# A change to a kernel

A Trainium2 kernel in raw Bass for eight cores. Each change is traced through the code before it is run; then its result is given, and at the end why.

## The inputs

From the reference program:

~~~python
kernel_name = 'mk_seq_preln_d1_jaxref_2048_846929'
def setup_inputs(seed: int = 0):
    np.random.seed(seed)
    _w = jnp.asarray
    def _L0_attn_setup():
        import jax, jax.numpy as jnp
        import numpy as np
        B, T, D, S = (4, 4096, 2048, 2048)
        EPS = 1e-05
        def _rmsnorm(x, w, eps):
            var = jnp.mean(jnp.square(x), axis=-1, keepdims=True)
            return x * jax.lax.rsqrt(var + eps) * w
        def _linear_scan(f, z):
            def step(h, fz):
                f_t, z_t = fz
                h = f_t * h + z_t
                return (h, h)
            h0 = jnp.zeros((f.shape[0], f.shape[2]), dtype=f.dtype)
            fT = jnp.swapaxes(f, 0, 1)
            zT = jnp.swapaxes(z, 0, 1)
            _, hs = jax.lax.scan(step, h0, (fT, zT))
            return jnp.swapaxes(hs, 0, 1)
        key = jax.random.key(seed)
        ks = jax.random.split(key, 10)
        sd = 1.0 / np.sqrt(D)
        ss = 1.0 / np.sqrt(S)
        return {'x': jax.random.normal(ks[0], (B, T, D), dtype=jnp.float32), 'rms_w': jnp.ones((D,), dtype=jnp.float32), 'Wf_w': jax.random.uniform(ks[1], (S, D), minval=-sd, maxval=sd, dtype=jnp.float32), 'Wf_b': jax.random.uniform(ks[2], (S,), minval=-sd, maxval=sd, dtype=jnp.float32), 'Wzg_w': jax.random.uniform(ks[3], (S, D), minval=-sd, maxval=sd, dtype=jnp.float32), 'Wz_w': jax.random.uniform(ks[4], (S, D), minval=-sd, maxval=sd, dtype=jnp.float32), 'Wga_w': jax.random.uniform(ks[5], (S, D), minval=-sd, maxval=sd, dtype=jnp.float32), 'Wgb_w': jax.random.uniform(ks[6], (S, D), minval=-sd, maxval=sd, dtype=jnp.float32), 'Wout_w': jax.random.uniform(ks[7], (D, S), minval=-ss, maxval=ss, dtype=jnp.float32), 'Wout_b': jax.random.uniform(ks[8], (D,), minval=-ss, maxval=ss, dtype=jnp.float32)}
    _L0_attn_in = _L0_attn_setup()
    def _L0_ffn_setup():
        import jax, jax.numpy as jnp
        import numpy as np
        TOPK = 2
        key = jax.random.key(seed)
        ks = jax.random.split(key, 6)
        B, T, H, S, r, ad = (2, 4096, 2048, 32, 16, 32)
        h = jax.random.normal(ks[0], (B, T, H), dtype=jnp.float32)
        Wr = jax.random.normal(ks[1], (S, H), dtype=jnp.float32) * 0.02
        U = jax.random.normal(ks[2], (S, H, r), dtype=jnp.float32) * 0.02
        V = jax.random.normal(ks[3], (S, r, H), dtype=jnp.float32) * 0.02
        attr = jax.random.normal(ks[4], (S, ad), dtype=jnp.float32) * 0.02
        Wa = jax.random.normal(ks[5], (1, ad), dtype=jnp.float32) * 0.02
        return {'h': h, 'Wr': Wr, 'U': U, 'V': V, 'attr': attr, 'Wa': Wa}
    _L0_ffn_in = _L0_ffn_setup()
    _d = {
        "L0_attn_x": _L0_attn_in["x"],
        "L0_attn_rms_w": _L0_attn_in["rms_w"],
        "L0_attn_Wf_w": _L0_attn_in["Wf_w"],
        "L0_attn_Wf_b": _L0_attn_in["Wf_b"],
        "L0_attn_Wzg_w": _L0_attn_in["Wzg_w"],
        "L0_attn_Wz_w": _L0_attn_in["Wz_w"],
        "L0_attn_Wga_w": _L0_attn_in["Wga_w"],
        "L0_attn_Wgb_w": _L0_attn_in["Wgb_w"],
        "L0_attn_Wout_w": _L0_attn_in["Wout_w"],
        "L0_attn_Wout_b": _L0_attn_in["Wout_b"],
        "L0_ffn_Wr": _L0_ffn_in["Wr"],
        "L0_ffn_U": _L0_ffn_in["U"],
        "L0_ffn_V": _L0_ffn_in["V"],
        "L0_ffn_attr": _L0_ffn_in["attr"],
        "L0_ffn_Wa": _L0_ffn_in["Wa"],
    }
    _x0 = _d["L0_attn_x"]
    _d["L0_attn_x"] = jax.random.normal(jax.random.fold_in(jax.random.key(seed), 1), (8, 2048, 2048), dtype=_x0.dtype)
    del _x0
    return _d
~~~

## The kernel

This version passes the check below. Parts that the changes do not touch are left out, as marked.

~~~python
import numpy as np
from contextlib import ExitStack
import concourse.bass as bass
import concourse.mybir as mybir
from concourse.bass_utils import run_bass_kernel_spmd
F32 = mybir.dt.float32
BF16 = mybir.dt.bfloat16
AF = mybir.ActivationFunctionType
ALU = mybir.AluOpType
AX = mybir.AxisListType
EPS = 1e-5
D = T = S = 2048
NE, R, AD = 32, 16, 32
KD = 16
NC = 16
NJ = 8
H = 512
GA, GB, ZG, Z, F = range(5)
A11, S3, A12, A22, S1, S2, S4 = range(7)
B11, T4, B21, B22, T1, T2, T3 = range(7)
BANK_A, BANK_D, BANK_B, BANK_C = range(4)
PRODUCTS = (("P1", A11, B11, BANK_A), ("P6", S2, T2, BANK_D), ("P7", S3, T3, BANK_B),
# ... lines 23 to 45 stand in the diff
        self.n = 0
        self.table = {}
    def mark(self, *key):
        self.n += self.step
        self.table[key] = self.n
        return self.step
    def at(self, *key):
        return self.known[key] if self.known else self.step
def build_program():
    return emit_program(emit_program({})[1])[0]
def emit_program(tables):
    nc = bass.Bass("TRN2", target_bir_lowering=False)
    x_h = nc.dram_tensor("x", [T, D], F32, kind="ExternalInput")
    wp_h = nc.dram_tensor("wp", [5 * NJ * 128, 4096], F32, kind="ExternalInput")
    wo_h = nc.dram_tensor("wo", [4 * 128, KD * 512], F32, kind="ExternalInput")
    u_h = nc.dram_tensor("u", [128, KD * 512], F32, kind="ExternalInput")
    v_h = nc.dram_tensor("v", [128, 4 * D], F32, kind="ExternalInput")
    wr_h = nc.dram_tensor("wr", [128, KD * NE], F32, kind="ExternalInput")
    rmsw_h = nc.dram_tensor("rmsw", [128, KD], F32, kind="ExternalInput")
    wfb_h = nc.dram_tensor("wfb", [128, KD], F32, kind="ExternalInput")
    woutb_h = nc.dram_tensor("woutb", [1, D], F32, kind="ExternalInput")
    attrt_h = nc.dram_tensor("attrt", [AD, NE], F32, kind="ExternalInput")
    wat_h = nc.dram_tensor("wat", [AD, 128], F32, kind="ExternalInput")
    id_h = nc.dram_tensor("idm", [128, 128], F32, kind="ExternalInput")
    out_h = nc.dram_tensor("out", [T, D], F32, kind="ExternalOutput")
    wob_h = nc.dram_tensor("wob", [4 * 128, KD * 512], BF16, kind="Internal")
    ub_h = nc.dram_tensor("ub", [128, KD * 512], BF16, kind="Internal")
# ... lines 73 to 75 left out
    E = es.enter_context
    aop = E(nc.sbuf_tensor("aop", [128, 2 * 7 * 8 * H], BF16))
    wset = E(nc.sbuf_tensor("wset", [128, 3 * 7 * 1024], BF16))
    cu = E(nc.sbuf_tensor("cu", [128, 6 * H], F32))
    sg = E(nc.sbuf_tensor("sg", [128, 2 * 2 * 1024], BF16))
    og = E(nc.sbuf_tensor("og", [128, 2 * 2 * 1024], BF16))
    zb = E(nc.sbuf_tensor("zb", [128, 2 * 2 * 1024], BF16))
    fh = E(nc.sbuf_tensor("fh", [128, 4 * 1024], BF16))
    idbf = E(nc.sbuf_tensor("idbf", [128, 128], BF16))
    rmsw = E(nc.sbuf_tensor("rmsw_s", [128, KD], F32))
    wfb = E(nc.sbuf_tensor("wfb_s", [128, KD], F32))
    wr_sb = E(nc.sbuf_tensor("wr_sb", [128, KD * NE], BF16))
    attrt = E(nc.sbuf_tensor("attrt_s", [AD, NE], F32))
    wat = E(nc.sbuf_tensor("wat_s", [AD, 128], F32))
# ... lines 90 to 92 left out
    lnp = E(nc.sbuf_tensor("lnp", [128, NC * 12], F32))
# ... lines 94 to 100 left out
    junk = E(nc.sbuf_tensor("junk", [128, 2 * NE], F32))
    ps = [E(nc.psum_tensor(f"ps{i}", [128, 512], F32)) for i in range(8)]
    def a_op(i, op):
        return aop[:, (i * 7 + op) * 8 * H:(i * 7 + op + 1) * 8 * H]
    def w_op(m, op):
        return wset[:, ((m % 3) * 7 + op) * 1024:((m % 3) * 7 + op + 1) * 1024]
    def c_u(g, k):
        return cu[:, ((g % 2) * 3 + k) * H:((g % 2) * 3 + k + 1) * H]
    def block_of(buf, i, q):
        off = (i * 2 + int(q[1]) - 1) * 1024 + (int(q[0]) - 1) * H
        return buf[:, off:off + H]
    def state_of(buf, i, b):
        return buf[:, (i * 2 + b) * 1024:(i * 2 + b + 1) * 1024]
# ... lines 114 to 120 stand in the diff
    wo_sb = [aop0[:, 0:8192], aop0[:, 8192:16384], aop0[:, 16384:24576], aop1[:, 0:8192]]
    u_sb = aop1[:, 8192:16384]
    v_sb = aop1[:, 16384:24576]
    h2t = [aop0[:, 24576:26624], aop0[:, 26624:28672]]
    x1 = [aop1[:, 24576:28672].bitcast(F32), cu[:, 0:2048], wset[:, 17408:21504].bitcast(F32),
          zb[:].bitcast(F32)]
    bout = sg[:].bitcast(F32)
# ... lines 128 to 132 left out
    psb = [p[:].bitcast(BF16) for p in ps]
    sc_ps = ps[7][:, 0:NE]
    gut_ps = psb[7][:, 512:1024]
    signals = {}
    def signal(name, step=1):
        signals[name] = Signal(E(nc.semaphore(name)), tables.get(name, {}), step)
        return signals[name]
# ... lines 140 to 146 stand in the diff
    wo_ld = [signal(f"wo_ld{n}", 16) for n in range(4)]
    uv_ld = [signal(f"uv_ld{n}", 16) for n in range(2)]
    b_ld = signal("b_ld", 16)
# ... lines 150 to 153 left out
    pe_tr = signal("pe_tr")
    pe_prod = signal("pe_prod")
    pe_wout = signal("pe_wout")
    pe_h2t = signal("pe_h2t")
    pe_route = signal("pe_route")
    pe_v = signal("pe_v")
# ... lines 160 to 166 stand in the diff
    act_bias = signal("act_bias")
    act_ln2 = signal("act_ln2")
    act_route = signal("act_route")
    dve_ln = signal("dve_ln")
    dve_ev = signal("dve_ev")
    dve_ssum = signal("dve_ssum")
    dve_tsum = signal("dve_tsum")
    dve_u = signal("dve_u")
    dve_gate = signal("dve_gate")
    dve_x1 = signal("dve_x1")
# ... lines 177 to 213 stand in the diff
                q = (m - 12) // 4
                e.dma_start(out=wob_h[q * 128:(q + 1) * 128, :], in_=wo_h[q * 128:(q + 1) * 128, :]
                            ).then_inc(cast_st.sem, cast_st.mark("wo", q))
            if m == 28:
                e.dma_start(out=ub_h[:, :], in_=u_h[:, :]).then_inc(cast_st.sem, cast_st.mark("u"))
            if m == 32:
# ... lines 220 to 233 stand in the diff
            for i in range(2):
                for b in range(2):
                    e.wait_ge(dve_gate.sem, dve_gate.at(j, i, "gated", b))
                    e.dma_start(out=gs_v[:, 4 * i:4 * i + 4, 2 * j + b, :],
                                in_=state_of(og, i, b).rearrange("p (q t) -> p q t", q=4)
                                ).then_inc(g_st[2 * i + b].sem, g_st[2 * i + b].mark(j))
        for b in range(2):
# ... lines 241 to 247 stand in the diff
        e.wait_ge(pe_prod.sem, pe_prod.at(NG - 1, "P3"))
        e.dma_start(out=wo_sb[3], in_=wob_h[384:512, :]).then_inc(wo_ld[3].sem, wo_ld[3].mark("all"))
        e.dma_start(out=u_sb, in_=ub_h[:, :]).then_inc(uv_ld[0].sem, uv_ld[0].mark("all"))
        e.wait_ge(dve_gate.sem, dve_gate.at(NJ - 1, 1, "gated", 1))
        load_x2(e, 1)
        load_g(e, 1)
        e.dma_start(out=v_sb, in_=vb_h[:, :]).then_inc(uv_ld[1].sem, uv_ld[1].mark("all"))
        for c in range(NC):
            if c + 2 < NC:
                e.wait_ge(dve_x1.sem, dve_x1.at(c, 3))
                load_x2(e, c + 2)
            if c % 2 == 1 and c // 2 + 2 < 8:
                e.wait_ge(pe_wout.sem, pe_wout.at(c, 3))
                if c == 3:
                    for b in range(2, 4):
                        e.wait_ge(g_st[b].sem, g_st[b].at(NJ - 2))
# ... lines 264 to 266 left out
        store_out(e, NC - 2)
        store_out(e, NC - 1)
        for c in range(NC - 4, NC):
            e.wait_ge(out_st[c % 4].sem, out_st[c % 4].at(c))
    def load_x2(e, c):
        e.dma_start(out=xin2[c % 2], in_=x_h[c * 128:(c + 1) * 128, :]
# ... lines 273 to 276 left out
    def store_out(e, c):
        e.wait_ge(dve_out.sem, dve_out.at(c, 3))
# ... lines 279 to 295 stand in the diff
            out = ps[4 * (g % 2) + bank][:]
            for kk in range(8):
                ins = e.matmul(out, w_op(m, wop)[:, kk * 128:(kk + 1) * 128],
                               a_op(i, op)[:, kk * H:(kk + 1) * H],
# ... lines 300 to 347 stand in the diff
                    e.wait_ge(dve_tsum.sem, dve_tsum.at(m, "T4"))
                    e.wait_ge(dve_u.sem, dve_u.at(g, "u3"))
                elif name == "P3":
                    if g in (0, 5):
# ... lines 352 to 365 stand in the diff
            if 2 <= c:
                e.wait_ge(dve_route.sem, dve_route.at(c - 2, "gu"))
                for k in range(4):
                    ins = e.transpose(gut_ps[:, k * 128:(k + 1) * 128],
                                      gu[c % 2][:, k * 128:(k + 1) * 128], idbf[:])
                ins.then_inc(pe_route.sem, pe_route.mark(c - 2, "gut"))
            wout(e, c, 1)
            if 2 <= c:
                if c == 2:
                    e.wait_ge(uv_ld[1].sem, uv_ld[1].at("all"))
                e.wait_ge(act_route.sem, act_route.at(c - 2, "gut"))
                for n in range(4):
                    if n == 3:
                        e.wait_ge(dve_out.sem, dve_out.at(c - 2, 0))
                    for k in range(4):
                        ins = e.matmul(ps[V_BANK[n]][:], gut[c % 2][:, k * 128:(k + 1) * 128],
                                       v_sb[:, k * D + n * 512:k * D + (n + 1) * 512],
                                       start=(k == 0), stop=(k == 3))
                    ins.then_inc(pe_v.sem, pe_v.mark(c - 2, n))
            if 1 <= c <= NC:
# ... lines 386 to 389 left out
                for k in range(KD):
                    if k == 8 and c >= 2:
                        e.wait_ge(dve_out.sem, dve_out.at(c - 2, 2))
                    ins = e.transpose(psb[4 + k // 8][:, (k % 8) * 128:(k % 8 + 1) * 128],
                                      h2[(c - 1) % 2][:, k * 128:(k + 1) * 128], idbf[:])
                ins.then_inc(pe_h2t.sem, pe_h2t.mark(c - 1))
            wout(e, c, 2)
            if 1 <= c <= NC:
                if c == 1:
                    e.wait_ge(uv_ld[0].sem, uv_ld[0].at("all"))
# ... lines 400 to 404 left out
                for k in range(KD):
                    ins = e.matmul(sc_ps, ht[:, k * 128:(k + 1) * 128], wr_sb[:, k * NE:(k + 1) * NE],
                                   start=(k == 0), stop=(k == KD - 1))
                ins.then_inc(pe_route.sem, pe_route.mark(c - 1, "sc"))
                for k in range(KD):
                    ins = e.matmul(ps[6][:], ht[:, k * 128:(k + 1) * 128], u_sb[:, k * 512:(k + 1) * 512],
                                   start=(k == 0), stop=(k == KD - 1))
                ins.then_inc(pe_route.sem, pe_route.mark(c - 1, "hu"))
            wout(e, c, 3)
    def wout(e, c, n):
        if c >= NC:
            return
        if c == 0:
            e.wait_ge(wo_ld[n].sem, wo_ld[n].at("all"))
# ... lines 419 to 422 left out
        for k in range(KD):
            if k == KD - 2 and n == 0 and c in (0, 8):
                e.wait_ge(dve_gate.sem, dve_gate.at(NJ - 1, c // 8, "gated", 1))
            if k < KD - 2:
                tokens = gt[:, k * 256 + (c % 2) * 128:k * 256 + (c % 2 + 1) * 128]
            else:
                tokens = state_of(og, c // 8, k - KD + 2)[:, (c % 8) * 128:(c % 8 + 1) * 128]
            ins = e.matmul(ps[n][:], tokens,
                           wo_sb[n][:, k * 512:(k + 1) * 512], start=False, stop=(k == KD - 1),
                           skip_group_check=True)
        ins.then_inc(pe_wout.sem, pe_wout.mark(c, n))
    def scalar_program(e):
        def scale_of(c):
            w = lnp[:, c * 12:(c + 1) * 12]
            e.wait_ge(dve_ln.sem, dve_ln.at("stat", c))
            e.activation(w[:, 4:6], w[:, 2:4], AF.Ln).then_inc(act_ln.sem, act_ln.mark("ln", c))
            e.wait_ge(act_ln.sem, act_ln.at("ln", c))
            e.activation(w[:, 6:8], w[:, 4:6], AF.Exp, scale=-0.5).then_inc(act_ln.sem, act_ln.mark("rs", c))
            e.wait_ge(act_ln.sem, act_ln.at("rs", c))
            e.activation(w[:, 9:11], w[:, 6:8], AF.Identity, scale=w[:, 11:12]
                         ).then_inc(act_ln.sem, act_ln.mark("shift", c))
# ... lines 444 to 450 stand in the diff
                             scale=rmsw[:, k:k + 1]).then_inc(act_ev.sem, act_ev.mark(c, k))
        def bias_of(c, n):
            if c > 0:
# ... lines 454 to 499 stand in the diff
            e.activation(c_u(g, 0), ps[4 * (g % 2) + BANK_A][:], AF.Identity).then_inc(act_c1.sem, act_c1.mark(g))
            if g == NG - 1:
                for n in range(3):
                    if n == 0:
                        e.wait_ge(cast_st.sem, cast_st.at("all"))
                        e.wait_ge(pe_prod.sem, pe_prod.at(NG - 2, "P3"))
# ... lines 506 to 525 stand in the diff
                    bias_of(0, n)
        for c in range(NC + 2):
            if 1 <= c <= NC:
# ... lines 529 to 532 left out
                e.activation(w[:, 4:5], w[:, 3:4], AF.Exp, scale=-0.5
                             ).then_inc(act_ln2.sem, act_ln2.mark("rs", c - 1))
                e.wait_ge(act_ln2.sem, act_ln2.at("rs", c - 1))
                e.activation(w[:, 5:6], w[:, 6:7], AF.Identity, scale=w[:, 4:5]
                             ).then_inc(act_ln2.sem, act_ln2.mark("shift", c - 1))
                e.wait_ge(act_ln2.sem, act_ln2.at("shift", c - 1))
                if c >= 3:
                    e.wait_ge(pe_h2t.sem, pe_h2t.at(c - 3))
                e.activation(h2[(c - 1) % 2][:, 0:1024], x1[(c - 1) % 4][:, 0:1024], AF.Identity,
                             bias=w[:, 5:6], scale=w[:, 4:5]).then_inc(act_ln2.sem, act_ln2.mark("h2", c - 1))
            if c >= 2:
                e.wait_ge(pe_route.sem, pe_route.at(c - 2, "gut"))
                e.activation(gut[c % 2], gut_ps, AF.Identity
                             ).then_inc(act_route.sem, act_route.mark(c - 2, "gut"))
            if 1 <= c < NC:
                bias_of(c, 3)
            if c + 1 < NC:
                bias_of(c + 1, 0)
                bias_of(c + 1, 1)
            if 1 <= c <= NC:
# ... lines 553 to 555 left out
                e.activation(h2t[(c - 1) % 2][:, 1024:2048], psb[5], AF.Identity
                             ).then_inc(act_ln2.sem, act_ln2.mark("h2t", c - 1))
            if c + 1 < NC:
                bias_of(c + 1, 2)
            if 1 <= c <= NC:
                r = rt[:, ((c - 1) % 2) * 16:((c - 1) % 2 + 1) * 16]
                e.wait_ge(dve_route.sem, dve_route.at(c - 1, "msk"))
                e.activation(pexp[:, ((c - 1) % 2) * NE:((c - 1) % 2 + 1) * NE], sc_ps, AF.Exp,
                             bias=r[:, 0:1], accum_out=r[:, 1:2]
                             ).then_inc(act_route.sem, act_route.mark(c - 1, "exp"))
    def vector_program(e):
# ... lines 567 to 574 stand in the diff
            e.wait_ge(dve_ln.sem, dve_ln.n)
            e.bn_aggr(w[:, 0:2], st).then_inc(dve_ln.sem, dve_ln.mark("aggr", c))
            e.wait_ge(dve_ln.sem, dve_ln.n)
            e.tensor_scalar(w[:, 3:4], w[:, 1:2], 1.0 + EPS, EPS * EPS, ALU.mult, ALU.add
                            ).then_inc(dve_ln.sem, dve_ln.mark("var", c))
            e.tensor_scalar_add(w[:, 2:3], w[:, 1:2], EPS).then_inc(dve_ln.sem, dve_ln.mark("var1", c))
# ... lines 581 to 598 stand in the diff
            e.tensor_tensor(a_op(i, S2), a_op(i, S1), a_op(i, A11), ALU.subtract
                            ).then_inc(dve_ssum.sem, dve_ssum.mark(i, "S2"))
            e.tensor_tensor(a_op(i, S3), a_op(i, A11), a_op(i, S3), ALU.subtract
                            ).then_inc(dve_ssum.sem, dve_ssum.mark(i, "S3"))
            e.wait_ge(dve_ssum.sem, dve_ssum.n)
            e.tensor_tensor(a_op(i, S4), a_op(i, A12), a_op(i, S2), ALU.subtract
                            ).then_inc(dve_ssum.sem, dve_ssum.mark(i, "S4"))
        def t_sums(m):
            e.wait_ge(w_ld[m % 3].sem, w_ld[m % 3].at(m))
            e.tensor_tensor(w_op(m, T1), w_op(m, T4), w_op(m, B11), ALU.subtract).then_inc(dve_tsum.sem, dve_tsum.mark(m, "T1"))
            e.tensor_tensor(w_op(m, T3), w_op(m, B22), w_op(m, T4), ALU.subtract).then_inc(dve_tsum.sem, dve_tsum.mark(m, "T3"))
            e.wait_ge(dve_tsum.sem, dve_tsum.n)
# ... lines 611 to 638 stand in the diff
                                 ).then_inc(dve_gate.sem, dve_gate.mark(j, i, "scan", b))
        def gated(j, i, b):
            e.wait_ge(dve_gate.sem, dve_gate.at(j, i, "scan", b))
            hb = fh[:, (2 + b) * 1024:(3 + b) * 1024]
            if i == 0:
# ... lines 644 to 672 stand in the diff
            e.wait_ge(pe_prod.sem, pe_prod.at(g, "P5"))
# ... lines 674 to 706 stand in the diff
        e.tensor_scalar_add(lnp3[:, :, 8:9], lnp3[:, :, 6:7], 1.0).then_inc(dve_ln.sem, dve_ln.mark("one"))
        scan(NJ - 1, 1, 1)
        gated(NJ - 1, 1, 0)
        gated(NJ - 1, 1, 1)
        e.wait_ge(dve_ln.sem, dve_ln.at("one"))
        for c in range(NC + 2):
            for n in range(4):
                if c < NC:
# ... lines 715 to 721 left out
                    e.scalar_tensor_tensor(x1[c % 4][:, cols], xin2[c % 2][:, cols],
                                           lnp[:, c * 12 + 8:c * 12 + 9], ps[n][:], ALU.mult, ALU.add
# ... lines 724 to 729 left out
                if n == 1 and 1 <= c <= NC:
                    h2t_half(e, c - 1)
                if n == 2 and 1 <= c <= NC:
                    route_head(e, c - 1)
                    route_tail(e, c - 1)
            if c < NC:
                norm2(e, c)
    def norm2(e, c):
# ... lines 738 to 746 left out
        e.wait_ge(act_ln2.sem, act_ln2.at("shift", c))
        if c >= 2:
            e.wait_ge(pe_h2t.sem, pe_h2t.at(c - 2))
        e.tensor_scalar(h2[c % 2][:, 1024:2048], x1[c % 4][:, 1024:2048], w[:, 4:5], w[:, 5:6],
                        ALU.mult, ALU.add).then_inc(dve_ln2.sem, dve_ln2.mark("h2", c))
    def h2t_half(e, c):
# ... lines 753 to 755 left out
        e.tensor_copy(h2t[c % 2][:, 0:1024], psb[4]).then_inc(dve_ln2.sem, dve_ln2.mark("h2t", c))
    def route_head(e, c):
# ... lines 758 to 760 left out
        e.wait_ge(pe_route.sem, pe_route.at(c, "sc"))
# ... lines 762 to 770 left out
    def route_tail(e, c):
        b = c % 2
        r = rt[:, b * 16:(b + 1) * 16]
        mk, px, gg, jk = (t[:, b * NE:(b + 1) * NE] for t in (msk, pexp, g0, junk))
        e.wait_ge(dve_route.sem, dve_route.n)
        e.wait_ge(act_route.sem, act_route.at(c, "exp"))
        e.scalar_tensor_tensor(gg, px, 1.0, mk, ALU.mult, ALU.mult, accum_out=r[:, 2:3]
                               ).then_inc(dve_route.sem, dve_route.mark(c, "g0"))
        e.wait_ge(dve_route.sem, dve_route.n)
        e.scalar_tensor_tensor(jk, gg, 1.0, awb[:], ALU.mult, ALU.mult, accum_out=r[:, 3:4]
                               ).then_inc(dve_route.sem, dve_route.mark(c, "gaw"))
        e.scalar_tensor_tensor(r[:, 4:5], r[:, 1:2], 1e-8, r[:, 2:3], ALU.mult, ALU.add
# ... lines 783 to 786 left out
        e.tensor_scalar(r[:, 6:7], r[:, 3:4], r[:, 5:6], 0.2, ALU.mult, ALU.mult
                        ).then_inc(dve_route.sem, dve_route.mark(c, "gate"))
        e.wait_ge(dve_route.sem, dve_route.n)
        e.tensor_scalar(r[:, 7:8], r[:, 6:7], 0.9, r[:, 5:6], ALU.add, ALU.mult
# ... lines 791 to 795 left out
        e.scalar_tensor_tensor(gu[b].rearrange("p (e r) -> p e r", r=R),
                               ps[6][:].rearrange("p (e r) -> p e r", r=R), r[:, 7:8],
                               gg.rearrange("p (e o) -> p e o", o=1).to_broadcast([128, NE, R]),
                               ALU.mult, ALU.mult).then_inc(dve_route.sem, dve_route.mark(c, "gu"))
    def add_v(e, c):
        for n in range(4):
            cols = slice(n * 512, (n + 1) * 512)
            e.wait_ge(pe_v.sem, pe_v.at(c, n))
            e.tensor_tensor(x1[c % 4][:, cols], x1[c % 4][:, cols], ps[V_BANK[n]][:], ALU.add
# ... lines 805 to 812 left out
def host_layouts(ins):
    order = ("Wga_w", "Wgb_w", "Wzg_w", "Wz_w", "Wf_w")
    f32 = lambda name: np.asarray(ins[name], dtype=np.float32)
    wp = np.empty((NJ, 5, 128, 2, 2, 8, 128), dtype=np.float32)
    for pr, name in enumerate(order):
# ... lines 818 to 826 left out
    rmsw = np.ascontiguousarray(f32("L0_attn_rms_w").reshape(KD, 128).T)
    wfb = np.ascontiguousarray(f32("L0_attn_Wf_b").reshape(KD, 128).T)
    woutb = np.ascontiguousarray(f32("L0_attn_Wout_b").reshape(1, D))
    attrt = np.ascontiguousarray(f32("L0_ffn_attr").T)
    wat = np.ascontiguousarray(np.broadcast_to(f32("L0_ffn_Wa").reshape(AD, 1), (AD, 128)))
    idm = np.eye(128, dtype=np.float32)
    return dict(wp=wp, wo=wo, u=u, v=v, wr=wr, rmsw=rmsw, wfb=wfb, woutb=woutb,
                attrt=attrt, wat=wat, idm=idm)
# ... lines 835 to 847 left out
~~~

## The check

Each version is built for the chip and then run in the instruction-level simulator with its race detector on. The run must end, and the outputs must be finite and agree with the reference within bounds. A version can fail by a data race, a semaphore race, a deadlock, NaN or inf, wrong values, a read of memory that it has not written, or a refusal by the build. The simulator fills memory that was never written with NaN and refuses most reads of bytes that still belong to an earlier tile. The race detector takes semaphore waits and drains, with what follows from them, as order. Queue order serves between TensorE's matmuls and transposes, except in the row-tile case below; on another engine it does not order a compute instruction's write after an earlier compute instruction's read, whatever the distance. It also counts as data races, when nothing orders them, two engines on one PSUM bank and 32-partition quadrant, reads included; two matmuls from different row tiles of one tiling mode into one bank and quadrant; and two Pool instructions in which different Q7 cores both read or both write the same 16 partitions, the cores being counted from each operand's start partition. A wait on an engine's compute instruction covers its earlier compute instructions. Most reads of SBUF or PSUM bytes last written under another tensor's name are refused, padding included.

## Change 1, to the kernel above

~~~diff
--- before.py
+++ after.py
@@ -23,23 +23,27 @@
             ("P5", S1, T1, BANK_C), ("P2", A12, B21, BANK_A), ("P4", A22, T4, BANK_B),
             ("P3", S4, B22, BANK_C))
 BANK_OF = {"11": BANK_A, "22": BANK_D, "21": BANK_B, "12": BANK_C}
-GROUPS = [(0, p, i) for i in range(2) for p in range(5)]
+STEPS = [(p, b, sc) for p, b in ((GA, 0), (GB, 0), (ZG, 0), (GA, 1), (GB, 1), (ZG, 1), (Z, 0), (Z, 1), (F, 0), (F, 1))
+         for sc in range(2)]
+NS = len(STEPS)
+GROUPS = [(0, p, 1) for p in range(5)]
 GROUPS += [(j, p, i) for j in range(1, NJ) for p in range(5) for i in range(2)]
 NG = len(GROUPS)
 WHEN = {key: g for g, key in enumerate(GROUPS)}
-SET_OF = [g if g < 10 else 5 + g // 2 for g in range(NG)]
+SET_OF = [5 + g if j == 0 else 5 * j + 5 + p for g, (j, p, i) in enumerate(GROUPS)]
 NSET = SET_OF[-1] + 1
-FIRST = [SET_OF.index(m) for m in range(NSET)]
-LAST = [NG - 1 - SET_OF[::-1].index(m) for m in range(NSET)]
-SUMS_IN = {FIRST[m] - (1 if m <= 10 else 2): m for m in range(1, NSET)}
-EV = 8
+FIRST = {m: SET_OF.index(m) for m in range(5, NSET)}
+LAST = {m: NG - 1 - SET_OF[::-1].index(m) for m in range(5, NSET)}
+SUMS_IN = {FIRST[m] - (1 if m <= 10 else 2): m for m in range(6, NSET)}
 V_BANK = (6, 4, 5, 6)
-def late(g):
-    return (8 + 2 * g, 9 + 2 * g) if g < 4 else (None, None)
+def step_bank(h):
+    return 2 * ((h // 2) % 2) + h % 2
+def quarter(step):
+    return str(step[1] + 1) + str(step[2] + 1)
 def tr_bank(c):
-    if c < 8:
-        return 4 + 2 * (c % 2)
-    return 4 * (((c - 8) // 2 + 1) % 2) + 2 * (c % 2)
+    return 4 + 2 * (c % 2)
+def dve_blocks(c):
+    return 8 * (c % 2)
 class Signal:
     def __init__(self, sem, known, step=1):
         self.sem, self.known, self.step = sem, known, step
@@ -114,7 +118,7 @@
     def fb_of(q):
         off = (int(q[1]) - 1) * 1024 + (int(q[0]) - 1) * H
         return fh[:, off:off + H]
-    xin0 = [a_op(1, op).bitcast(F32) for op in (S1, S2, S4)]
+    xin0 = [a_op(i, op).bitcast(F32) for i in range(2) for op in (S1, S2, S4)]
     xn0 = [sg[:, 2048:4096], og[:, 2048:4096], zb[:, 2048:4096]]
     aop0 = aop[:, 0:7 * 8 * H]
     aop1 = aop[:, 7 * 8 * H:14 * 8 * H]
@@ -140,7 +144,7 @@
     const_ld = signal("const_ld", 16)
     idbf_ld = signal("idbf_ld", 16)
     wr_ld = signal("wr_ld", 16)
-    x_ld = [signal(f"x_ld{b}", 16) for b in range(3)]
+    x_ld = [signal(f"x_ld{b}", 16) for b in range(6)]
     w_ld = [signal(f"w_ld{s}", 16) for s in range(3)]
     cast_st = signal("cast_st", 16)
     g_st = [signal(f"g_st{b}", 16) for b in range(4)]
@@ -160,7 +164,6 @@
     pool_xn = signal("pool_xn")
     act_aw = signal("act_aw")
     act_ln = signal("act_ln")
-    act_xn = signal("act_xn")
     act_ev = signal("act_ev")
     act_c1 = signal("act_c1")
     act_gate = signal("act_gate")
@@ -177,37 +180,31 @@
     dve_ln2 = signal("dve_ln2")
     dve_route = signal("dve_route")
     dve_out = signal("dve_out")
-    def wait_xn(e, c):
-        sig = pool_xn if c % 2 else act_xn
-        e.wait_ge(sig.sem, sig.at(c))
-    def xn_of(e, c):
-        w = lnp[:, c * 12:(c + 1) * 12]
-        e.wait_ge(x_ld[c % 3].sem, x_ld[c % 3].at(c))
-        e.wait_ge(act_ln.sem, act_ln.at("shift", c))
-        if c >= 3:
-            e.wait_ge(pe_tr.sem, pe_tr.at(c - 3))
-        if c % 2:
-            e.tensor_scalar(xn0[c % 3], xin0[c % 3], w[:, 7:8], w[:, 10:11], ALU.mult, ALU.add
-                            ).then_inc(pool_xn.sem, pool_xn.mark(c))
-        else:
-            e.activation(xn0[c % 3], xin0[c % 3], AF.Identity, bias=w[:, 10:11], scale=w[:, 7:8]
-                         ).then_inc(act_xn.sem, act_xn.mark(c))
     def pool_program(e):
         def load_w(m):
-            if m >= 3:
+            if m in (3, 4, 5, 6, 7):
+                e.wait_ge(pe_prod.sem, pe_prod.at("step", m - 3, 1, 1))
+            elif m >= 8:
                 e.wait_ge(pe_prod.sem, pe_prod.at(LAST[m - 3], "P3"))
             n = m if m < 5 else m - 5
             e.dma_start(out=wset[:, (m % 3) * 7168:(m % 3) * 7168 + 4096],
                         in_=wp_h[n * 128:(n + 1) * 128, :]).then_inc(w_ld[m % 3].sem, w_ld[m % 3].mark(m))
+        def xn_of(c):
+            w = lnp[:, c * 12:(c + 1) * 12]
+            e.wait_ge(x_ld[c % 6].sem, x_ld[c % 6].at(c))
+            e.wait_ge(act_ln.sem, act_ln.at("shift", c))
+            if c >= 3:
+                e.wait_ge(pe_tr.sem, pe_tr.at(c - 3))
+            e.tensor_scalar(xn0[c % 3], xin0[c % 6], w[:, 7:8], w[:, 10:11], ALU.mult, ALU.add
+                            ).then_inc(pool_xn.sem, pool_xn.mark(c))
         e.dma_start(out=idbf[:], in_=id_h[:, :]).then_inc(idbf_ld.sem, idbf_ld.mark("all"))
+        e.wait_ge(x_ld[2].sem, x_ld[2].at(2))
         for m in range(3):
             load_w(m)
-        for c in (1, 3, 5, 7, 9):
-            xn_of(e, c)
+        for c in range(NC):
+            xn_of(c)
         for m in range(3, NSET):
             load_w(m)
-            if m <= 5:
-                xn_of(e, 2 * m + 5)
             if m == 8:
                 e.dma_start(out=wr_sb[:], in_=wr_h[:, :]).then_inc(wr_ld.sem, wr_ld.mark("all"))
             if 12 <= m < 28 and m % 4 == 0:
@@ -220,14 +217,11 @@
                 e.dma_start(out=vb_h[:, :], in_=v_h[:, :]).then_inc(cast_st.sem, cast_st.mark("all"))
     def sync_program(e):
         def load_x(c):
-            if c >= 3:
-                wait_xn(e, c - 3)
-            e.dma_start(out=xin0[c % 3], in_=x_h[c * 128:(c + 1) * 128, :]
-                        ).then_inc(x_ld[c % 3].sem, x_ld[c % 3].mark(c))
-        load_x(0)
-        for dst, src in ((rmsw[:], rmsw_h), (wfb[:], wfb_h), (attrt[:], attrt_h), (wat[:], wat_h)):
-            e.dma_start(out=dst, in_=src[:, :]).then_inc(const_ld.sem, const_ld.mark("all"))
-        for c in range(1, NC):
+            if c >= 6:
+                e.wait_ge(pool_xn.sem, pool_xn.at(c - 6))
+            e.dma_start(out=xin0[c % 6], in_=x_h[c * 128:(c + 1) * 128, :]
+                        ).then_inc(x_ld[c % 6].sem, x_ld[c % 6].mark(c))
+        for c in range(NC):
             load_x(c)
         gs_v = gs_h.ap().rearrange("(q p) (k t) -> p q k t", p=128, t=256)
         for j in range(NJ - 1):
@@ -241,7 +235,7 @@
             e.wait_ge(g_st[b].sem, g_st[b].at(NJ - 2))
         e.wait_ge(pe_prod.sem, pe_prod.at(LAST[NSET - 3], "P3"))
         load_g(e, 0)
-        e.wait_ge(dve_gate.sem, dve_gate.at(WHEN[NJ - 1, Z, 1], "12"))
+        e.wait_ge(dve_gate.sem, dve_gate.at(NJ - 1, Z, 1, "12"))
         e.dma_start(out=bout, in_=woutb_h[:, :].to_broadcast([128, D])).then_inc(b_ld.sem, b_ld.mark("all"))
         e.wait_ge(pe_prod.sem, pe_prod.at(LAST[NSET - 2], "P3"))
         load_x2(e, 0)
@@ -279,17 +273,32 @@
         e.dma_start(out=out_h[c * 128:(c + 1) * 128, :], in_=x1[c % 4]
                     ).then_inc(out_st[c % 4].sem, out_st[c % 4].mark(c))
     def wait_evac(e, c):
-        e.wait_ge(dve_ev.sem, dve_ev.at(c))
+        if dve_blocks(c):
+            e.wait_ge(dve_ev.sem, dve_ev.at(c))
         e.wait_ge(act_ev.sem, act_ev.at(c, KD - 1))
     def tensor_program(e):
         def transpose_x(c):
-            wait_xn(e, c)
-            if 2 <= c < 10:
+            e.wait_ge(pool_xn.sem, pool_xn.at(c))
+            if c >= 2:
                 wait_evac(e, c - 2)
             for k in range(KD):
                 ins = e.transpose(psb[tr_bank(c) + k // 8][:, (k % 8) * 128:(k % 8 + 1) * 128],
                                   xn0[c % 3][:, k * 128:(k + 1) * 128], idbf[:])
             ins.then_inc(pe_tr.sem, pe_tr.mark(c))
+        def step(h):
+            p, b, sc = STEPS[h]
+            if b == 0 and sc == 0:
+                e.wait_ge(w_ld[p % 3].sem, w_ld[p % 3].at(p))
+            if h >= 4:
+                free(0, STEPS[h - 4][0], 0, quarter(STEPS[h - 4]))
+            elif h == 0:
+                e.wait_ge(act_aw.sem, act_aw.at("all"))
+            out = ps[step_bank(h)][:]
+            for k in range(KD):
+                ins = e.matmul(out, w_op(p, ((B11, T4), (B21, B22))[k // 8][sc])[:, (k % 8) * 128:(k % 8 + 1) * 128],
+                               a_op(0, ((A11, A12), (S3, A22))[b][k // 8])[:, (k % 8) * H:(k % 8 + 1) * H],
+                               start=(k == 0), stop=(k == KD - 1))
+            ins.then_inc(pe_prod.sem, pe_prod.mark("step", p, b, sc))
         def product(g, name, op, wop, bank):
             j, p, i = GROUPS[g]
             m = SET_OF[g]
@@ -300,48 +309,52 @@
                                start=(kk == 0 and name in ("P1", "P6", "P7", "P5")), stop=(kk == 7),
                                skip_group_check=True)
             ins.then_inc(pe_prod.sem, pe_prod.mark(g, name))
+        def free(j, p, i, q):
+            if p in (GA, ZG, F):
+                e.wait_ge(act_gate.sem, act_gate.at(j, p, i, q))
+            else:
+                e.wait_ge(dve_gate.sem, dve_gate.at(j, p, i, q))
         def bank_free(g, q):
-            if g < 0:
-                return
-            if GROUPS[g][1] in (GA, ZG, F):
-                e.wait_ge(act_gate.sem, act_gate.at(g, q))
-            else:
-                e.wait_ge(dve_gate.sem, dve_gate.at(g, q))
+            if g == 0:
+                h = NS - 4 + BANK_OF[q]
+                free(0, STEPS[h][0], 0, quarter(STEPS[h]))
+            elif g >= 2:
+                free(*GROUPS[g - 2], q)
         e.wait_ge(const_ld.sem, const_ld.at("all"))
         e.matmul(ps[0][:, 0:NE], wat[:, :], attrt[:, :], start=True, stop=True
                  ).then_inc(pe_aw.sem, pe_aw.mark("all"))
         e.wait_ge(idbf_ld.sem, idbf_ld.at("all"))
-        for c in range(8):
+        for c in range(4):
             transpose_x(c)
-        e.wait_ge(act_aw.sem, act_aw.at("all"))
+        for h in range(NS):
+            if h in (0, 6):
+                for c in range(4):
+                    wait_evac(e, 4 * (h // 6) + c)
+            step(h)
+            if 4 + h < NC:
+                transpose_x(4 + h)
         for g in range(NG):
             j, p, i = GROUPS[g]
             m = SET_OF[g]
-            a, b = late(g)
-            pa, pb = late(g - 1) if g > 0 else (None, None)
             for name, op, wop, bank in PRODUCTS:
                 if name == "P1":
                     e.wait_ge(w_ld[m % 3].sem, w_ld[m % 3].at(m))
-                    if g in (0, 5):
-                        wait_evac(e, 8 * i + 6)
-                        wait_evac(e, 8 * i + 7)
-                    if pa is not None:
-                        wait_evac(e, pa)
-                    bank_free(g - 2, "11")
+                    if g in (0, 1):
+                        wait_evac(e, NC - 2)
+                        wait_evac(e, NC - 1)
+                    bank_free(g, "11")
                 elif name == "P6":
                     e.wait_ge(dve_tsum.sem, dve_tsum.at(m, "T2"))
                     if g in (0, 5):
                         e.wait_ge(dve_ssum.sem, dve_ssum.at(i, "S2"))
-                    bank_free(g - 2, "22")
+                    bank_free(g, "22")
                 elif name == "P7":
                     e.wait_ge(dve_tsum.sem, dve_tsum.at(m, "T3"))
                     if g in (0, 5):
                         e.wait_ge(dve_ssum.sem, dve_ssum.at(i, "S3"))
-                    if pb is not None:
-                        wait_evac(e, pb)
-                    bank_free(g - 2, "21")
+                    bank_free(g, "21")
                 elif name == "P5":
-                    bank_free(g - 2, "12")
+                    bank_free(g, "12")
                 elif name == "P2":
                     e.wait_ge(act_c1.sem, act_c1.at(g))
                 elif name == "P4":
@@ -352,14 +365,6 @@
                         e.wait_ge(dve_ssum.sem, dve_ssum.at(i, "S4"))
                     e.wait_ge(dve_u.sem, dve_u.at(g, "22"))
                 product(g, name, op, wop, bank)
-                if name == "P5" and a is not None:
-                    bank_free(g - 1, "11")
-                    bank_free(g - 1, "22")
-                    transpose_x(a)
-                if name == "P4" and b is not None:
-                    bank_free(g - 1, "21")
-                    bank_free(g - 1, "12")
-                    transpose_x(b)
         e.wait_ge(wr_ld.sem, wr_ld.at("all"))
         for c in range(NC + 2):
             wout(e, c, 0)
@@ -444,7 +449,7 @@
         def evac_of(c):
             i, half, t0 = c // 8, (c // 4) % 2, (c % 4) * 128
             e.wait_ge(pe_tr.sem, pe_tr.at(c))
-            for k in range(EV, KD):
+            for k in range(dve_blocks(c), KD):
                 dst = a_op(i, (A11, A12, S3, A22)[2 * half + k // 8])
                 e.activation(dst[:, (k % 8) * H + t0:(k % 8) * H + t0 + 128],
                              psb[tr_bank(c) + k // 8][:, (k % 8) * 128:(k % 8 + 1) * 128], AF.Identity,
@@ -454,46 +459,50 @@
                 e.wait_ge(dve_x1.sem, dve_x1.at(c - 1, n))
             e.activation(ps[n][:], bout[:, n * 512:(n + 1) * 512], AF.Identity,
                          bias=lnp[:, c * 12 + 9:c * 12 + 10]).then_inc(act_bias.sem, act_bias.mark(c, n))
-        def gate_of(g, q):
-            j, p, i = GROUPS[g]
-            bank = ps[4 * (g % 2) + BANK_OF[q]]
-            if q == "11":
-                e.wait_ge(pe_prod.sem, pe_prod.at(g, "P2"))
-            else:
-                e.wait_ge(dve_u.sem, dve_u.at(g, q))
+        def gate_of(j, p, i, q, bank):
             if p == F:
                 blk = 2 * j + int(q[1]) - 1
                 if (j, i) != (0, 0):
                     jp, ip = (j, 0) if i else (j - 1, 1)
                     e.wait_ge(dve_gate.sem, dve_gate.at(jp, ip, "scan", int(q[1]) - 1))
                 e.activation(fb_of(q), bank[:], AF.Sigmoid, bias=wfb[:, blk:blk + 1]
-                             ).then_inc(act_gate.sem, act_gate.mark(g, q))
+                             ).then_inc(act_gate.sem, act_gate.mark(j, p, i, q))
                 return
             if p == ZG:
-                e.wait_ge(dve_gate.sem, dve_gate.at(WHEN[j, GB, i], q))
+                e.wait_ge(dve_gate.sem, dve_gate.at(j, GB, i, q))
             elif j > 0:
-                e.wait_ge(dve_gate.sem, dve_gate.at(WHEN[j - 1, Z, i], q))
+                e.wait_ge(dve_gate.sem, dve_gate.at(j - 1, Z, i, q))
             elif i == 1:
                 e.wait_ge(pe_tr.sem, pe_tr.at(NC - 1))
             e.activation(block_of(sg, i, q), bank[:], AF.Silu if p == GA else AF.Sigmoid
-                         ).then_inc(act_gate.sem, act_gate.mark(g, q))
+                         ).then_inc(act_gate.sem, act_gate.mark(j, p, i, q))
+        def group_gate(g, q):
+            if q == "11":
+                e.wait_ge(pe_prod.sem, pe_prod.at(g, "P2"))
+            else:
+                e.wait_ge(dve_u.sem, dve_u.at(g, q))
+            gate_of(*GROUPS[g], q, ps[4 * (g % 2) + BANK_OF[q]])
+        for dst, src in ((rmsw[:], rmsw_h), (wfb[:], wfb_h), (attrt[:], attrt_h), (wat[:], wat_h)):
+            e.dma_start(out=dst, in_=src[:, :]).then_inc(const_ld.sem, const_ld.mark("all"))
         e.wait_ge(pe_aw.sem, pe_aw.at("all"))
         e.activation(awb[:], ps[0][:, 0:NE], AF.Sigmoid).then_inc(act_aw.sem, act_aw.mark("all"))
         e.wait_ge(const_ld.sem, const_ld.at("all"))
-        for c in range(8):
+        e.activation(junk[:, 0:1], rmsw[:, 0:1], AF.Exp)
+        for c in range(5):
             scale_of(c)
-            if c % 2 == 0:
-                xn_of(e, c)
             if c >= 1:
                 evac_of(c - 1)
-        evac_of(7)
-        scale_of(8)
-        scale_of(9)
-        xn_of(e, 8)
+        for h in range(NS):
+            if 5 + h < NC:
+                scale_of(5 + h)
+            p, b, sc = STEPS[h]
+            if p in (GA, ZG, F):
+                e.wait_ge(pe_prod.sem, pe_prod.at("step", p, b, sc))
+                gate_of(0, p, 0, quarter(STEPS[h]), ps[step_bank(h)])
+            if 4 + h < NC:
+                evac_of(4 + h)
         for g in range(NG):
-            p = GROUPS[g][1]
-            a, b = late(g)
-            gates = p in (GA, ZG, F)
+            gates = GROUPS[g][1] in (GA, ZG, F)
             e.wait_ge(pe_prod.sem, pe_prod.at(g, "P1"))
             if g >= 2:
                 e.wait_ge(dve_u.sem, dve_u.at(g - 2, "u2"))
@@ -506,20 +515,8 @@
                     e.dma_start(out=wo_sb[n], in_=wob_h[n * 128:(n + 1) * 128, :]
                                 ).then_inc(wo_ld[n].sem, wo_ld[n].mark("all"))
             if gates:
-                gate_of(g, "22")
-                gate_of(g, "11")
-            if a is not None:
-                evac_of(a)
-            if gates:
-                gate_of(g, "21")
-            if b is not None:
-                evac_of(b)
-            if gates:
-                gate_of(g, "12")
-            if g < 3:
-                scale_of(late(g + 1)[0])
-                scale_of(late(g + 1)[1])
-                xn_of(e, late(g + 1)[0])
+                for q in ("22", "11", "21", "12"):
+                    group_gate(g, q)
             if g == NG - 1:
                 e.wait_ge(b_ld.sem, b_ld.at("all"))
                 for n in range(4):
@@ -567,8 +564,8 @@
         def stats_of(c):
             w = lnp[:, c * 12:(c + 1) * 12]
             st = stats[:, (c % 2) * 24:(c % 2 + 1) * 24]
-            x = xin0[c % 3]
-            e.wait_ge(x_ld[c % 3].sem, x_ld[c % 3].at(c))
+            x = xin0[c % 6]
+            e.wait_ge(x_ld[c % 6].sem, x_ld[c % 6].at(c))
             for q in range(4):
                 e.bn_stats(st[:, 6 * q:6 * q + 6], x[:, q * 512:(q + 1) * 512]
                            ).then_inc(dve_ln.sem, dve_ln.mark("bns", c, q))
@@ -581,18 +578,17 @@
             e.tensor_scalar_mul(w[:, 11:12], w[:, 0:1], -1.0).then_inc(dve_ln.sem, dve_ln.mark("stat", c))
         def evac_of(c):
             i, half, t0 = c // 8, (c // 4) % 2, (c % 4) * 128
-            dst = a_op(i, S3 if half else A11).rearrange("p (k t) -> p k t", k=8)[:, 0:EV, t0:t0 + 128]
+            if not dve_blocks(c):
+                return
+            dst = a_op(i, S3 if half else A11).rearrange("p (k t) -> p k t", k=8)[:, :, t0:t0 + 128]
             e.wait_ge(pe_tr.sem, pe_tr.at(c))
-            e.tensor_tensor(dst, psb[tr_bank(c)][:, 0:EV * 128].rearrange("p (k t) -> p k t", k=EV),
-                            rmsw[:, 0:EV].rearrange("p (k o) -> p k o", o=1).to_broadcast([128, EV, 128]),
+            e.tensor_tensor(dst, psb[tr_bank(c)].rearrange("p (k t) -> p k t", k=8),
+                            rmsw[:, 0:8].rearrange("p (k o) -> p k o", o=1).to_broadcast([128, 8, 128]),
                             ALU.mult).then_inc(dve_ev.sem, dve_ev.mark(c))
         def s_sums(i):
-            for c in (8 * i + 6, 8 * i + 7):
-                e.wait_ge(act_ev.sem, act_ev.at(c, KD - 1))
-                e.wait_ge(dve_ev.sem, dve_ev.at(c))
-            if i == 1:
-                wait_xn(e, NC - 2)
-                wait_xn(e, NC - 1)
+            wait_evac(e, 8 * i + 6)
+            wait_evac(e, 8 * i + 7)
+            e.wait_ge(pool_xn.sem, pool_xn.at(NC - 1))
             e.tensor_tensor(a_op(i, S1), a_op(i, S3), a_op(i, A22), ALU.add
                             ).then_inc(dve_ssum.sem, dve_ssum.mark(i, "S1"))
             e.wait_ge(dve_ssum.sem, dve_ssum.n)
@@ -611,28 +607,28 @@
             e.tensor_tensor(w_op(m, T2), w_op(m, B22), w_op(m, T1), ALU.subtract).then_inc(dve_tsum.sem, dve_tsum.mark(m, "T2"))
             e.wait_ge(dve_tsum.sem, dve_tsum.n)
             e.tensor_tensor(w_op(m, T4), w_op(m, B21), w_op(m, T2), ALU.subtract).then_inc(dve_tsum.sem, dve_tsum.mark(m, "T4"))
-        def gate(g, q):
-            j, p, i = GROUPS[g]
-            bank = ps[4 * (g % 2) + BANK_OF[q]]
+        def gate_of(j, p, i, q, bank):
+            if j == 0 and i == 1:
+                e.wait_ge(pe_tr.sem, pe_tr.at(NC - 1))
+            if p == GB:
+                e.wait_ge(act_gate.sem, act_gate.at(j, GA, i, q))
+                if j > 0:
+                    e.wait_ge(g_st[2 * i + int(q[1]) - 1].sem, g_st[2 * i + int(q[1]) - 1].at(j - 1))
+                dst = block_of(og, i, q)
+            else:
+                e.wait_ge(act_gate.sem, act_gate.at(j, ZG, i, q))
+                dst = block_of(zb, i, q)
+            e.tensor_tensor(dst, bank[:], block_of(sg, i, q), ALU.mult
+                            ).then_inc(dve_gate.sem, dve_gate.mark(j, p, i, q))
+        def group_gate(g, q):
             if q == "11":
                 e.wait_ge(pe_prod.sem, pe_prod.at(g, "P2"))
             else:
                 e.wait_ge(dve_u.sem, dve_u.at(g, q))
-            if j == 0 and i == 1:
-                e.wait_ge(pe_tr.sem, pe_tr.at(NC - 1))
-            if p == GB:
-                e.wait_ge(act_gate.sem, act_gate.at(WHEN[j, GA, i], q))
-                if j > 0:
-                    e.wait_ge(g_st[2 * i + int(q[1]) - 1].sem, g_st[2 * i + int(q[1]) - 1].at(j - 1))
-                dst = block_of(og, i, q)
-            else:
-                e.wait_ge(act_gate.sem, act_gate.at(WHEN[j, ZG, i], q))
-                dst = block_of(zb, i, q)
-            e.tensor_tensor(dst, bank[:], block_of(sg, i, q), ALU.mult
-                            ).then_inc(dve_gate.sem, dve_gate.mark(g, q))
+            gate_of(*GROUPS[g], q, ps[4 * (g % 2) + BANK_OF[q]])
         def scan(j, i, b):
-            e.wait_ge(act_gate.sem, act_gate.at(WHEN[j, F, i], "2" + str(b + 1)))
-            e.wait_ge(act_gate.sem, act_gate.at(WHEN[j, F, i], "1" + str(b + 1)))
+            e.wait_ge(act_gate.sem, act_gate.at(j, F, i, "2" + str(b + 1)))
+            e.wait_ge(act_gate.sem, act_gate.at(j, F, i, "1" + str(b + 1)))
             e.wait_ge(dve_gate.sem, dve_gate.n)
             e.tensor_tensor_scan(fh[:, (2 + b) * 1024:(3 + b) * 1024], fh[:, b * 1024:(b + 1) * 1024],
                                  state_of(zb, i, b), s0[:, b:b + 1] if i else 0.0, ALU.mult, ALU.add
@@ -644,29 +640,37 @@
                 e.tensor_copy(s0[:, b:b + 1], hb[:, 1023:1024]).then_inc(dve_gate.sem, dve_gate.mark(j, i, "state", b))
             e.tensor_tensor(state_of(og, i, b), state_of(og, i, b), hb, ALU.mult
                             ).then_inc(dve_gate.sem, dve_gate.mark(j, i, "gated", b))
-        e.wait_ge(const_ld.sem, const_ld.at("all"))
-        for c in range(8):
+        for c in range(5):
             stats_of(c)
-            if c >= 1:
+            if c == 2:
+                e.wait_ge(const_ld.sem, const_ld.at("all"))
+            if c >= 2:
                 evac_of(c - 1)
-            if c == 5:
-                t_sums(0)
-        evac_of(7)
-        s_sums(0)
-        stats_of(8)
-        stats_of(9)
+        for h in range(NS):
+            if 5 + h < NC:
+                stats_of(5 + h)
+            p, b, sc = STEPS[h]
+            if p in (GB, Z):
+                e.wait_ge(pe_prod.sem, pe_prod.at("step", p, b, sc))
+                gate_of(0, p, 0, quarter(STEPS[h]), ps[step_bank(h)])
+            if 4 + h < NC:
+                evac_of(4 + h)
+            if h == 13:
+                s_sums(1)
+            if h == 15:
+                t_sums(5)
+                s_sums(0)
+        scan(0, 0, 0)
         for g in range(NG):
             j, p, i = GROUPS[g]
-            a, b = late(g)
             base = 4 * (g % 2)
             bank_b, bank_c, bank_d = ps[base + BANK_B], ps[base + BANK_C], ps[base + BANK_D]
             c1, u2, u3 = c_u(g, 0), c_u(g, 1), c_u(g, 2)
-            after = g > 0 and GROUPS[g - 1][1] == F
+            jp, pp, ip = GROUPS[g - 1] if g > 0 else (0, F, 0)
+            after = pp == F
             e.wait_ge(pe_prod.sem, pe_prod.at(g, "P6"))
             e.wait_ge(act_c1.sem, act_c1.at(g))
             e.tensor_tensor(u2, bank_d[:], c1, ALU.add).then_inc(dve_u.sem, dve_u.mark(g, "u2"))
-            if g < 3:
-                stats_of(late(g + 1)[0])
             e.wait_ge(pe_prod.sem, pe_prod.at(g, "P7"))
             e.wait_ge(dve_u.sem, dve_u.at(g, "u2"))
             e.tensor_tensor(u3, bank_b[:], u2, ALU.add).then_inc(dve_u.sem, dve_u.mark(g, "u3"))
@@ -674,33 +678,24 @@
             e.wait_ge(dve_u.sem, dve_u.at(g, "u3"))
             e.tensor_tensor(bank_d[:], bank_c[:], u3, ALU.add).then_inc(dve_u.sem, dve_u.mark(g, "22"))
             if after:
-                jp, ip = GROUPS[g - 1][0], GROUPS[g - 1][2]
                 scan(jp, ip, 1)
             if p in (GB, Z):
-                gate(g, "22")
-                gate(g, "11")
-            if a is not None:
-                evac_of(a)
+                group_gate(g, "22")
+                group_gate(g, "11")
             if g in SUMS_IN:
                 t_sums(SUMS_IN[g])
             e.wait_ge(pe_prod.sem, pe_prod.at(g, "P4"))
             e.tensor_tensor(bank_b[:], bank_b[:], u2, ALU.add).then_inc(dve_u.sem, dve_u.mark(g, "21"))
             if p in (GB, Z):
-                gate(g, "21")
-            if b is not None:
-                evac_of(b)
+                group_gate(g, "21")
             if after:
                 gated(jp, ip, 0)
             e.wait_ge(pe_prod.sem, pe_prod.at(g, "P3"))
             e.tensor_tensor(bank_c[:], bank_c[:], u2, ALU.add).then_inc(dve_u.sem, dve_u.mark(g, "12"))
             if p in (GB, Z):
-                gate(g, "12")
+                group_gate(g, "12")
             if after:
                 gated(jp, ip, 1)
-            if g < 3:
-                stats_of(late(g + 1)[1])
-            if g == 4:
-                s_sums(1)
             if p == F:
                 scan(j, i, 0)
         lnp3 = lnp[:].rearrange("p (c w) -> p c w", w=12)
~~~

### Trace

1. The hunks, in order.
 - Constants: `STEPS` gives 20 direct steps (j=0, i=0). `GROUPS` keeps only i=1 for j=0, and `FIRST`, `LAST` and `SUMS_IN` become dicts from set 5. `tr_bank` is 4 or 6; `dve_blocks` is 0 or 8.
 - `xin0`: six slots, the S1, S2, S4 regions of both a_op halves. `x_ld` has six semaphores; `act_xn` goes.
 - Pool: does every `xn_of`; `load_w` waits on steps for m=3..7.
 - Sync: `load_x` waits `pool_xn.at(c-6)`; the constant DMAs move to ACT.
 - PE: `step(h)` is added on banks 0..3, transposes are interleaved, and `bank_free` is rewritten.
 - ACT: gate keys become (j,p,i,q); there is a step loop and an Exp into `junk`.
 - DVE: step loop, `s_sums(1)` at h=13, `t_sums(5)` and `s_sums(0)` at h=15, `scan(0,0,0)` before the groups.

2. Step numbering by hand. Pairs in order: GA0 is h=0,1; GB0 2,3; ZG0 4,5; GA1 6,7; GB1 8,9; ZG1 10,11; Z0 12,13; Z1 14,15; F0 16,17; F1 18,19. `step_bank`: h=0..3 give 0,1,2,3, and h=16..19 give 0..3 again. `NS - 4 + BANK_OF[q]` for "11","21","22","12" must name the step that last used that physical bank: bank 0 gives h=16, bank 1 gives 17, bank 2 gives 18, bank 3 gives 19. Group 0 therefore waits for the release of exactly the bank it overwrites. Closed.

3. Do the transposes share a bank with steps? They use banks 4,5 (c even) and 6,7 (c odd); steps use 0..3. Reuse at c waits `wait_evac(e, c - 2)`. For even c only ACT reads, and `wait_evac` waits `act_ev`. For odd c DVE reads `psb[6]` and ACT reads `psb[7]`, which are different banks. Group 1 takes banks 4..7 after waiting for evacuations 14 and 15. Bank 0, used by the `awb` matmul, is guarded at h=0 by `act_aw`. No bank conflict.

4. Can the startup deadlock? `load_x(6)` waits `pool_xn.at(0)`. Pool waits for x 2, queues three weight loads, then runs `xn_of(0)`, which needs ACT shift 0, which needs DVE stats 0; none of these depends on load 6. At h=0, PE `transpose_x(4)` needs pool_xn 4: shift 4 is in ACT's opening loop and pe_tr 1 precedes it. At h=10, ACT `scale_of(15)` needs stats 15, x_ld 15, pool_xn 9 and pe_tr 6, which PE issues after step 2. Pool `load_w(3)` follows xn 15, which needs pe_tr 12, issued after step 8; weight 3 is first needed at h=12. The chain moves forward.

5. Weight slots. Slot 0 is reloaded by m=3 after ("step",0,1,1)=h7, the last GA step. m=4 waits for h=9, m=5 for h=11, m=6 for h=15, m=7 for h=19. Each is the last step reading that slot, so the loads are ordered. `t_sums(5)` writes T4 and the sum areas of slot 2 after w_ld 5, hence after h=11. Closed.

6. The `xin0` regions against sums. S1, S2 and S4 of both halves hold x until Pool's `xn_of` reads them. `s_sums` waits `pool_xn.at(NC - 1)`, which covers Pool's earlier reads, and DVE's own stats reads finish before shift 15, on which that Pool instruction waits. Writes to S1, S2 and S4 are safe.

7. `s_sums(0)` also writes S3. Who still reads S3? The step operand is `a_op(0, ((A11, A12), (S3, A22))[b][k // 8])`: with b=1, k=0..7 reads region S3 of half 0, where `evac_of` for c=4..7 left the A21 block. The readers are h=6..11, 14, 15, and also h=18 and 19 (F, b=1).
 The writer is `e.tensor_tensor(a_op(i, S3), a_op(i, A11), a_op(i, S3), ALU.subtract)`, in place over the same bytes: half 0, columns 4096 to 8191 of `aop`.

8. Question: does anything hold that write until step 19 has read S3? From the gate of h=15 on, DVE's waits before it are that gate's, on `pe_prod.at("step", Z, 1, 1)`, the sixteenth step, and on `act_gate.at(0, ZG, 0, "22")`; `t_sums(5)` on w_ld 5, which implies only h=11, and on its own `dve_tsum`; `wait_evac` for c=6 and 7; `pool_xn` 15, implying pe_tr 12; and DVE's own `dve_ssum`. None mentions h=16..19. A wait on F steps comes only after the sums, first through `scan(0, 0, 0)`.

9. The reverse order: do h=18 and 19 wait for the write? Step 18 waits `free(0, Z, 0, "21")`, a `dve_gate` increment at DVE's h=14; step 19 waits the one at h=15. Both precede `s_sums(0)` on DVE. The `dve_ssum` waits on PE stand only in the groups. So neither side orders the other: 16 matmuls (8 per step) read a 4096-column region while a VectorE write to it is free to run. The Trainium architecture page of the Trainium skill says engines run in parallel and synchronise only through semaphores.

10. Could distance in time close it? After h=15, PE still has steps 16 and 17, 32 matmuls of N=512, about 3.5 µs a step by the Trainium skill's TensorE page. DVE runs four T sums and two S sums first. The times are comparable, and the detector takes no time as order in any case. The pair is unordered on every schedule; if the write lands early, the F gate of tokens 512..1023 would be computed from A11 − A21.

11. The remaining places. `s_sums(1)` at h=13 overwrites half 1 only, which no step reads. The ACT write to `junk` is far ahead of the routing writes and is covered by later ACT increments on which DVE waits. `fb_of` for (0,0) has no earlier reader, and group F writes wait on the scans. `const_ld` is waited at its final count by PE, ACT and DVE. Sum set 6 falls at group 0. These hold.

12. Forecast: slot, bank and startup chains close. One fault stands, certain on every schedule: the in-place S3 write of `s_sums(0)` at h=15 against the S3 reads of steps 18 and 19. A data race should be reported first; wrong values are only a possible consequence.

Verdict before the run: it fails with a data race (chance of passing: 4 in 100).

### Result

The version failed with a data race.

~~~text
RaceCondition: Single-core race (core 0)
WRITE(aop) without proper synchronization with prior op READ(aop) which is PE instruction #562, but this WRITE is only synchronized with PE instructions through #513.
Prior Instruction I-2503 :  PE Matmult out=[dt.float32@ps3_set:[[512, 128], [1, 512]]] in=[dt.bfloat16@aop_set+4096:[[57344, 128], [1, 512]], dt.bfloat16@wset_set+8192:[[21504, 128], [1, 128]]] start_tensor_calc=True stop_tensor_calc=False tile_size=(128, 128) tile_position=(0, 0) 
Current Instruction I-10145 : DVE TensorTensor out=[dt.bfloat16@aop_set+4096:[[57344, 128], [1, 4096]]] in=[dt.bfloat16@aop_set:[[57344, 128], [1, 4096]], dt.bfloat16@aop_set+4096:[[57344, 128], [1, 4096]]] op=AluOpType.subtract  update:S[dve_ssum]++1
~~~

## Trying a fix

Steps 7 to 9 found this fault. The write I-10145 is the in-place S3 subtract of `s_sums(0)`, `aop_set+4096`. Sixteen matmuls per step after PE #513 put #562 first in step 19, hence `ps3`. The write must wait for `("step", F, 1, 1)`.

~~~diff
--- before.py
+++ after.py
@@ -595,4 +595,6 @@
             e.tensor_tensor(a_op(i, S2), a_op(i, S1), a_op(i, A11), ALU.subtract
                             ).then_inc(dve_ssum.sem, dve_ssum.mark(i, "S2"))
+            if i == 0:
+                e.wait_ge(pe_prod.sem, pe_prod.at("step", F, 1, 1))
             e.tensor_tensor(a_op(i, S3), a_op(i, A11), a_op(i, S3), ALU.subtract
                             ).then_inc(dve_ssum.sem, dve_ssum.mark(i, "S3"))
~~~

The wait for step 19 also covers step 18, since PE completes in order, and these are the last readers of half 0's S3 as direct operand. No deadlock should follow: steps 16 to 19 need only weight set 4 and the DVE gates of h=12 to 15, all issued before `s_sums(0)`. S1 and S2 stay free of the wait. The remaining risk is a fault hidden behind the first race, in the group handover or in left-out lines. Chance of passing: 88 in 100.

The patched version failed with a data race.

~~~text
RaceCondition: Single-core race (core 0)
WRITE(ps0) without proper synchronization with prior op READ(ps0) which is Activation instruction #514, but this WRITE is only synchronized with Activation instructions through #509.
Prior Instruction I-1306 : ACT Activation out=[dt.bfloat16@fh_set:[[4096, 128], [1, 512]]] in=[dt.float32@ps0_set:[[512, 128], [1, 512]], dt.float32@wfb_s_set+14:[[16, 128], [1, 1]], 1, 0] func=ActivationFunctionType.Sigmoid  update:S[act_gate]++1
Current Instruction I-1314 : ACT Activation out=[dt.float32@ps0_set:[[512, 128], [1, 512]]] in=[dt.float32@sg_set:[[2048, 128], [1, 512]], dt.float32@lnp_set+9:[[192, 128], [1, 1]], 1, 0] func=ActivationFunctionType.Identity  update:S[act_bias]++1
~~~

### A second try, on top of the first

The first fault is gone; one it hid now shows, and the trace missed it. The group list shrank from 80 to 75, so the last group is g=74, not 79, and `4 * (g % 2)` puts it on `ps0` to `ps3` instead of `ps4` to `ps7`. The prior instruction, Activation #514, is its F gate "11" reading `ps0` (`wfb` offset 14 is j=7). The current one is `bias_of(0, 0)`, writing `ps0` on the same engine, synchronized only through #509; queue order does not cover this write after that read. Changed `GROUPS` set it off. `bias_of(0, n)` for all four banks must first wait for ACT's last gate, "12", whose own waits cover DVE and PE. One wait before the loop mends all four.

~~~diff
--- before.py
+++ after.py
@@ -519,4 +519,5 @@
                     group_gate(g, q)
             if g == NG - 1:
+                e.wait_ge(act_gate.sem, act_gate.at(NJ - 1, F, 1, "12"))
                 e.wait_ge(b_ld.sem, b_ld.at("all"))
                 for n in range(4):
~~~

The wait names an increment that ACT has already issued at that point, so it cannot deadlock, and it covers gates "22", "11" and "21" as well. Banks 4 to 7 now belong to group 73, whose ACT reads precede the bias increments. The shifted parity also moves the last `c_u` slots under `x1[1]`, but those reads precede gate "12". Left-out tail lines that relied on the old parity remain the main risk. Chance of passing: 85 in 100.

The patched version passed the check.

The first wait was run alone: the first race went and the second showed. The passing run has both waits; the second was not tested alone, and the patched version was not run on a chip. The first wait supplies a missing order between two engines; the second supplies the order that the check asks for between two ScalarE instructions. Both keep the direct steps. The first holds VectorE at h=15 until step 19, so S4 waits too, although its region has no such reader. The second waits for gate "12" before all four banks, where each needs its own gate; per-bank waits, or swapped group parity, were other places to mend.

## Why change 1 failed

The first race is decided by the rule on the Trainium skill's architecture page that engines run in parallel and only semaphores order them. On a chip, F could therefore read A11 − A21 (not run). The earlier passing kernel had no direct steps: there the only PE reader of S3 waited on `dve_ssum`.

The second race rests on the check's rule that, off TensorE, queue order does not order a compute instruction's write after an earlier compute instruction's read, whatever the distance. Under that rule an engine other than TensorE that rewrites bytes which an earlier compute instruction of its own has read needs a wait that covers that read, direct or by way of another engine's waits, or an explicit drain.

Before the change that wait came indirectly. The last group was odd and used the upper banks, so `bias_of(0, n)` wrote banks last read by the group before it. ScalarE's own gates in the last group wait on `"scan"` of (NJ - 1, 0), and those scans wait on the earlier F gates. With 75 groups the last group reads the low banks itself, and no later scan is waited for before the bias writes.

The trace in hindsight. The forecast of a data race was right, and steps 7 to 9 decided the first one: the S3 readers, the newest wait on PE, and no reverse wait in steps 18 and 19. It was incomplete: the second run showed a race that the first had hidden.

Three steps need correction. Step 1 says "`FIRST`, `LAST` and `SUMS_IN` become dicts from set 5": `SUMS_IN` was a dict already and now starts at set 6. Step 11 says "The remaining places" and "These hold", but does not look at the last group, whose banks the shorter list moved. Step 12 says "One fault stands"; there were two. Step 2 checked the bank parity only where the steps hand over to group 0.

Step 10's timing was an estimate and nothing rested on it. The patched version passed, and no run contradicted the startup and slot closures of steps 4 to 6.

To carry over. When new matmuls read raw data from a region that a later in-place sum overwrites, list every reader through the last loop trip and find the writer's wait that covers that last one, direct or by way of another engine's waits; a wait on a middle trip, such as h=15 of 20, is not enough. When a list changes length, redo the bank parity at its last entry as well as its first, and follow it into the code after the loop.
